# A change to a kernel

A Trainium2 kernel in raw Bass. Each change is traced through the code before it is run; then its result is given, and at the end why.

## The inputs

From the reference program:

~~~python
kernel_name = 'mk_lm_tower_d1_tok_ids256_r4_e03eda'
~~~

The reference program's inputs, by name, type and shape:

~~~text
x: int32 [4, 512]
mask_BSS_b0_1: bool [4, 512, 512]
fside_BSS_rel_dist: float32 [4, 512, 512]
L0_tok_atom_embed: float32 [100, 64]
L0_tok_neighbor_embed: float32 [100, 64]
L0_tok_w_rd: float32 [64]
L0_tok_w1: float32 [128, 64]
L0_tok_b1: float32 [64]
L0_tok_gamma: float32 [64]
L0_tok_beta: float32 [64]
L0_tok_w2: float32 [64, 64]
L0_tok_b2: float32 [64]
L0_attn_pos_phases: float32 [4096, 32]
L0_attn_window_deltas: float32 [5]
L0_attn_mc_w: float32 [64, 64]
L0_attn_mc_b: float32 [64]
L0_attn_hop_w1: float32 [96, 64]
L0_attn_hop_b1: float32 [64]
L0_attn_hop_w2: float32 [64, 132]
L0_attn_hop_b2: float32 [132]
L0_attn_cpe_w: float32 [64, 32]
L0_attn_cpe_b: float32 [32]
L0_attn_ve_w: float32 [64, 64]
L0_attn_ve_b: float32 [64]
L0_attn_kce_w: float32 [64, 64]
L0_attn_kce_b: float32 [64]
L0_attn_ksk_w1: float32 [128, 64]
L0_attn_ksk_b1: float32 [64]
L0_attn_ksk_w2: float32 [64, 32]
L0_attn_ksk_b2: float32 [32]
L0_attn_sg_w1: float32 [64, 32]
L0_attn_sg_b1: float32 [32]
L0_attn_sg_w2: float32 [32, 1]
L0_attn_sg_b2: float32 [1]
L0_attn_ln_g: float32 [64]
L0_attn_ln_b: float32 [64]
L0_attn_out_w: float32 [64, 64]
L0_attn_out_b: float32 [64]
L0_ffn_Wg: float32 [64, 8]
L0_ffn_bg: float32 [8]
L0_ffn_W1: float32 [8, 64, 128]
L0_ffn_b1: float32 [8, 128]
L0_ffn_W2: float32 [8, 128, 64]
L0_ffn_b2: float32 [8, 64]
~~~

## The kernel

This version passes the check below. Parts that the changes do not touch are left out, as marked.

~~~python
from contextlib import ExitStack
import numpy as np
import concourse.bass as bass
from concourse import mybir
F32 = mybir.dt.float32
F32R = mybir.dt.float32r
BF16 = mybir.dt.bfloat16
U8 = mybir.dt.uint8
I8 = mybir.dt.int8
I32 = mybir.dt.int32
ALU = mybir.AluOpType
ACT = mybir.ActivationFunctionType
AX_X = mybir.AxisListType.X
P = 128
B, L, D = 4, 512, 64
NG, NH_ = 2, 2
NC = L // P
ATOMS = 100
PH, H, W = 32, 4, 5
E, HID = 8, 128
SGH = 32
EPS = 1e-5
BIG = 2.0 ** 100
PI = float(np.float32(np.pi))
TWO_PI = 6.283185
C1 = 6.28125
C2 = float(2 * np.pi - 6.28125)
ROUND = 1.5 * 2.0 ** 23
RS_BITS, RS_A, RS_B, RS_C, RS_D = 1595601536.0, -2.42901563461125, 1.2658638376298397, 1.3383844523617254, 1.1492265884538582
MASK_ROWS = 32
BIAS_AT, MASK_AT = D, D + MASK_ROWS
HB = 6
VK = 2 * (2 * D + PH)
EARLY = [("atom_T1", D + 1, ATOMS), ("neigh_T", D, ATOMS), ("w1a_b1", D + 1, D), ("w1b", D, D),
         ("w_rd", D, 1), ("part_id", P, 1), ("pick", B, B)]
FOLD = [("ident", P, P), ("gamma", P, 1), ("beta", P, 1), ("w2_bd", P, P), ("b2_rows", P, D), ("tri", P, P),
        ("half_ones", P, NH_), ("pp_tok", P, NC * PH), ("deltas", P, W), ("kce_T_bd", P, P), ("ksk1c_bd", P, P), ("ksk1c_dup", D, P),
        ("kce_b", D, 1), ("ksk_b1", P, 1), ("vk_bd", P, VK), ("vk_b", P, VK), ("ln_g", P, 1), ("out_bd", P, P),
        ("ln_b", D, P), ("out_w", D, D), ("out_b", P, D)]
LATE = [("pp_T", PH, L), ("hop1x_bd", P, P), ("hop1p", PH, P), ("hop_b1", P, 1), ("ksk1x_bd", P, P),
        ("sg1_bd", P, 2 * SGH), ("sg_b1", 2 * SGH, 1), ("sg2_bd", 2 * SGH, 2), ("sg_b2", P, 1),
        ("ksk2_bd", P, 2 * PH), ("ksk_b2", P, PH), ("hop2c_bd", P, 2 * P), ("hop_b2c", P, P),
        ("hop2w_bd", P, 2 * H), ("hop_b2w", P, H)]
FFN = [("wg_bd", P, 2 * E), ("bg", P, E), ("e_w1", P, E * HID), ("e_w2", P, E * D), ("e_b2", P, D),
       ("tie", P, E)]
ORDER = ("T0 T0 T0 T0 T1 T1 T0 T0 T1 T0 T1 P0 P0 T1 P0 T1 Q0 P0 T1 W0 P0 Q0 P1 Q0 P1 Q0 C0 Q0 Q0 P1 Q0 Q0 P1 C0 "
         "C0 P1 C0 P1 C0 Q1 C0 Q1 C0 Q1 C0 C0 X0 C1 X0 Q1 X0 Q1 Q1 X0 Q1 X0 X0 X0 X0 Q1 X0 C1 C1 X0 C1 X0 C1 "
         "X0 C1 X0 C1 X0 C1 X0 C1 X0 X1 X0 X0 X1 X0 X0 X1 X0 X0 X1 X0 X0 X1 X1 X1 X1 X1 X0 X1 X1 X1 X1 X1 X1 "
         "X1 X1 X1 X1 X1 X1 X1 X1 X1 X1").split()
def follow(stages):
    running = {}
    for name in ORDER:
        if name not in running:
            running[name] = stages[name[0]](int(name[1]))
        next(running[name])
def offsets(table):
    at, out = 0, {}
    for name, rows, cols in table:
        out[name] = (rows, at, at + cols)
        at += cols
    return out, at
def tower(nc, ids, dist, mask, early, folded, late, ffn, mrows, out):
    early_at, early_n = offsets(EARLY)
# ... lines 64 to 66 left out
    with ExitStack() as ctx:
        def sb(name, shape, dt=F32):
            return ctx.enter_context(nc.sbuf_tensor(name, shape, dt))
        def sem(name):
            return ctx.enter_context(nc.semaphore(name))
        bank = [ctx.enter_context(nc.psum_tensor(f"bank{i}", [P, 512], F32)) for i in range(8)]
# ... lines 73 to 76 left out
        def view(tile, table):
            return {k: tile[0:r, a:b] for k, (r, a, b) in table.items()}
        K = view(early_sb, early_at) | view(late_sb, late_at) | view(ffn_sb, ffn_at) | view(fold_sb, fold_at)
        ones = sb("ones", [P, 512])
        invpos = sb("invpos", [P, L])
        w_mean = sb("w_mean", [D + 1, 2])
        w1ac = sb("w1ac", [D + 1, D])
        w1bc = sb("w1bc", [D, D])
        PM = P + NH_
# ... lines 86 to 101 left out
        NA = NC * PH + W
# ... lines 103 to 136 left out
        kph = sb("kph", [P, NG, 2, 8, PH])
        kph_abs = sb("kph_abs", [P, 2, 8, PH])
# ... lines 139 to 159 left out
        q_t = dist_flat[:, 0:1024].rearrange("p (c f i) -> p c f i", f=NH_, i=P)
        k_t = dist_flat[:, 1024:2048].rearrange("p (c f i) -> p c f i", f=NH_, i=P)
        s_m = dist_flat[:, 2048:3072].rearrange("p (a k f i) -> p a k f i", a=2, k=2, i=P)
# ... lines 163 to 197 left out
        S = {n: sem(n) for n in names}
# ... lines 199 to 204 left out
        def v8(t):
            return t.rearrange("p c f d -> p (c f) d")
        def bc(t, n):
            return t.unsqueeze(2).broadcast_to([P, t.shape[1], n])
        def bc_rows(t, n):
            return t.unsqueeze(2).broadcast_to([t.shape[0], t.shape[1], n])
        def rows_bc(t, n):
            return t.unsqueeze(1).broadcast_to([P, n, t.shape[1]])
        def b3(i):
            return bank[i][:, :].rearrange("p (t d) -> p t d", d=D)
        def with_mean(n):
            return bank[5 + 2 * n][:, 0:2 * PM].rearrange("p (c d) -> p c d", d=PM)
        def rows_of(n):
            return with_mean(n)[:, :, 0:P].rearrange("p c (f d) -> p c f d", d=D)
        def means_of(n):
            return with_mean(n)[:, :, P:PM]
        def pair(t, c):
            return t[:, c, :, :].rearrange("p f d -> p (f d)")
        def hid_rows(at):
            return bank[first_bank[at] if at < 3 else hid_bank[at % 3]][:, :]
        def flat(t):
            return t.rearrange("p a b -> p (a b)")
        def values(g):
            return vk[:, g, :, 2 * D:4 * D].rearrange("p c (f d) -> p c f d", d=D)
        @block.sync
        def _(sp):
            sp.dma_start(ids_sb, ids).then_inc(ids_in, 16)
            sp.dma_start(early_sb[:, :], early).then_inc(early_in, 16)
            def load_pair(g):
                at = slice(2 * g * (NC * L // 4), (2 * g + 2) * (NC * L // 4))
                sp.dma_start(mask_in[:, 2 * g:2 * g + 2], mask[:, at].rearrange("p (b c l) -> p b c l", b=2, c=NC)).then_inc(masks_in[g], 16)
                for b in (2 * g, 2 * g + 1):
                    sp.dma_start(dist_sb[:, b], dist[b].rearrange("p (c j) -> p c j", c=NC)).then_inc(dist_in[b], 16)
# ... lines 238 to 255 left out
        def _(pool):
            nc.gpsimd.iota(invpos[:, :], [[1, L]], base=1, channel_multiplier=0,
                           allow_small_or_imprecise_dtypes=True).then_inc(S["pos_set"], 1)
            nc.gpsimd.memset(spin[:, :], 0.5).then_inc(S["spin_set"], 1)
            nc.gpsimd.memset(ones[:, :], 1.0).then_inc(S["ones_set"], 1)
            nc.gpsimd.memset(half_pi[:, :], PI / 2).then_inc(S["ones_set"], 1)
            nc.gpsimd.memset(sq[:, :, D:D + 1], EPS).then_inc(S["ones_set"], 1)
# ... lines 263 to 291 left out
            def project(g):
                if g:
                    yield
                yield
                yield
                yield
                yield
                yield
            def queries(g):
                for _ in range(8):
                    yield
            def chunks(g):
                for _ in range(9):
                    yield
            def weights(g):
                yield
            def experts(g):
                for _ in range(25):
                    yield
            follow({"T": token, "P": project, "Q": queries, "C": chunks, "W": weights, "X": experts})
        @block.scalar
        def _(act):
# ... lines 314 to 348 left out
            def project(g):
# ... lines 350 to 356 left out
                if g:
                    act.wait_ge(S["vk_set"], NC)
                    for c in range(NC):
                        act.wait_ge(S["vk_mm"], NC * g + c + 1)
                        nc.scalar.copy(vk[:, g, c], bank[(3, 0)[c % 2]][:, 0:VK]).then_inc(S["vk_set"], 1)
                    yield
                act.wait_ge(S["hop_mm"], g + 1)
# ... lines 364 to 382 left out
                act.wait_ge(S["vk_set"], NC * (g + 1))
                nc.scalar.activation(kph[:, g, 0].rearrange("p (c f) q -> p c (f q)", f=2), vk[:, g, :, 4 * D:VK],
                                     ACT.Tanh).then_inc(S["kq_tanh"], 1)
                for k in range(2):
                    act.wait_ge(S["center_set"], 2 * g + k + 1)
                    half = flat(t_c[:, g, 4 * k:4 * k + 4])
                    nc.scalar.activation(half, half, ACT.Tanh).then_inc(S["center_tanh"], 1)
                yield
                act.wait_ge(S["st_set"], g + 1)
                nc.scalar.activation(kph[:, g, 1], kph[:, g, 1], ACT.Tanh).then_inc(S["st_tanh"], 1)
                yield
            def queries(g):
                act.wait_ge(S["w_pre"], g + 1)
                nc.scalar.activation(wexp[:], wexp[:], ACT.Exp).then_inc(S["w_exp"], 1)
                yield
                act.wait_ge(S["kq_tanh"], g + 1)
                act.wait_ge(S["st_tanh"], g + 1)
                if g:
                    act.wait_ge(S["k_feat"], 2 * g)
                nc.scalar.activation(kph_abs[:], kph[:, g], ACT.Abs).then_inc(S["kph_abs_set"], 1)
                yield
                act.wait_ge(S["kph_abs_set"], g + 1)
                for k in range(2):
                    for n, src, bias, scale in ((3, kph[:, g, k], None, TWO_PI / 2), (2, kph_abs[:, k], half_pi, -TWO_PI / 2)):
                        ins = nc.scalar.activation(feat[:, g, k, :, n * PH:(n + 1) * PH], src, ACT.Sin, scale=scale,
                                                   **({"bias": bias[:, :]} if bias is not None else {}))
                    ins.then_inc(S["k_feat"], 1)
                yield
                if g:
                    act.wait_ge(S["k_feat"], 2 * g + 1)
                    act.wait_ge(S["gcr_set"], 2)
                    for t in range(2):
                        nc.scalar.mul(feat[:, g, 0, t, D:P], feat[:, g, 0, t, D:P], gcr[:, g, t:t + 1])
# ... lines 416 to 429 left out
                for k in range(2):
                    act.wait_ge(S["th_set"], 2 * g + k + 1)
                    nc.scalar.activation(thn[:, 4 * k:4 * k + 4], th[:, 4 * k:4 * k + 4], ACT.Abs).then_inc(S["tha_set"], 1)
                    if g:
                        act.wait_ge(S["q_sum"], 2 * g)
# ... lines 435 to 444 left out
            def chunks(g):
                for k in range(2):
                    act.wait_ge(S["ktr_mm"], 2 * g + k + 1)
                    if g:
                        act.wait_ge(S["out_mm"], NC * g)
                    nc.scalar.copy(k_t[:, 2 * k:2 * k + 2].rearrange("p c f i -> p (c f i)"),
                                   bank[4 + k][:, :]).then_inc(S["ktr_set"], 1)
                yield
                for k in range(2):
                    act.wait_ge(S["qtr_mm"], 2 * g + k + 1)
                    nc.scalar.copy(q_t[:, 2 * k:2 * k + 2].rearrange("p c f i -> p (c f i)"),
                                   bank[6 + k][:, :]).then_inc(S["qtr_set"], 1)
                yield
# ... lines 458 to 472 left out
            def weights(g):
                act.wait_ge(ffn_in, 32)
                nc.scalar.copy(eb2[picked, 0:D], K["e_b2"][picked, :]).then_inc(S["b2_hi"], 1)
                nc.scalar.copy(w1lo[:, :], rest_in).then_inc(S["w1_hi"], 1)
                nc.scalar.copy(w1hi[:, :], K["e_w1"]).then_inc(S["w1_hi"], 1)
                yield
            def experts(g):
                act.wait_ge(S["x2t_mm"], g + 1)
                nc.scalar.copy(x2_t[:, :], bank[x_bank[g]][:, :]).then_inc(S["x2t_set"], 1)
                yield
                if g == 0:
                    act.wait_ge(S["x2_scaled"], 1)
                    nc.scalar.copy(xhl[:, :, D:2 * D], v8(x2[:])).then_inc(S["x2_hi"], 1)
                yield
                for k in range(2):
                    act.wait_ge(S["xp1_mm"], 2 * g + k + 1)
                    nc.scalar.copy(xp1[g][:, 512 * k:512 * k + 512], bank[x_bank[g] + k][:, :]).then_inc(S["xp1_set"], 1)
                yield
                yield
                for k in range(2):
                    act.wait_ge(S["xp2_mm"], 2 * g + k + 1)
                    nc.scalar.copy(xp2[g][:, 512 * k:512 * k + 512], bank[x_bank[g] + k][:, :]).then_inc(S["xp2_set"], 1)
                yield
                def copy_y(k):
                    act.wait_ge(S["y_mm"], 8 * g + 4 * k + 4)
                    if g:
                        act.wait_ge(S["yt_mm"], k + 1)
                    if g and k:
                        for n in range(2):
                            nc.scalar.copy(y_t[:, k, 2 * P * n:2 * P * (n + 1)], bank[2][:, 2 * P * n:2 * P * (n + 1)]).then_inc(S["y_copied"], 1)
                    else:
                        nc.scalar.copy(y_t[:, k], bank[2][:, :]).then_inc(S["y_copied"], 1)
                for n in range(19):
                    if n == 10:
                        copy_y(0)
                    if n < 16:
                        at = 16 * g + n
                        act.wait_ge(S["hid_mm"], at + 1)
                        if at >= HB:
                            act.wait_ge(S["y_mm"], (at - HB) // 2 + 1)
                        nc.scalar.activation(hid[:, at % HB], hid_rows(at), ACT.Gelu).then_inc(S["hid_set"], 1)
                    if n == 18 and g == 0:
                        copy_y(1)
                    yield
# ... lines 517 to 521 left out
        def _(pe):
            ident = K["ident"]
            def spin_products(n, i):
                for _ in range(n):
                    nc.tensor.matmul(bank[i][:, :], spin[:, 0:P], spin[:, :], start=True, stop=True)
            def fold():
                pe.wait_ge(fold_in, 16)
                nc.tensor.matmul(bank[3][:, 0:P], K["kce_T_bd"], K["ksk1c_bd"], start=True, stop=True)
                nc.tensor.matmul(bank[3][:, P:P + 1], K["ksk1c_dup"], K["kce_b"], start=True, stop=True)
                nc.tensor.matmul(bank[3][:, P + 64:P + 64 + D], K["ln_b"], K["out_w"], start=True,
                                 stop=True).then_inc(S["fold_mm"], 1)
            def token(g):
                if g == 0:
                    def spread(n):
                        nc.tensor.matmul(bank[n][0:ATOMS, :], pick_bf[:, n * ATOMS:(n + 1) * ATOMS], ids_bf[:, :],
                                         start=True, stop=True).then_inc(S["spread_mm"], 1)
                    pe.wait_ge(S["spin_set"], 1)
                    spin_products(7, 7)
                    pe.wait_ge(S["ids_set"], 2)
                    spread(0)
# ... lines 542 to 562 left out
                def rows(f):
                    return bank[4][f * D:(f + 1) * D, :]
# ... lines 565 to 570 left out
                for j in range(NC):
                    for f in range(NH_):
                        b = 2 * g + f
                        if j % 2 == 0:
                            pe.wait_ge(S["dist_masked"], 2 * b + j // 2 + 1)
                        mm = nc.tensor.matmul(rows(f), neigh[:, b, j], dist_sb[:, b, j], start=False,
                                              stop=(j == NC - 1), skip_group_check=True)
                mm.then_inc(S["h1_mm"], 1)
# ... lines 579 to 581 left out
                if g:
                    spin_products(3, 2)
                pe.wait_ge(S["h1_copied"], g + 1)
                if g:
                    pe.wait_ge(S["h1_norm"], g)
                for c in range(NC):
                    mm = nc.tensor.transpose(bank[6][:, c * P:(c + 1) * P], h1_t[:, c * P:(c + 1) * P], ident)
                mm.then_inc(S["h1t_mm"], 1)
                yield
                if g == 0:
                    spin_products(6, 2)
                pe.wait_ge(S["h1_norm"], g + 1)
                if g:
                    pe.wait_ge(S["h_set"], g)
                pe.wait_ge(S["h_mean_set"], g) if g else pe.wait_ge(S["neigh_set"], 2)
                for c in range(NC):
                    mm = nc.tensor.transpose(bank[7][:, c * P:(c + 1) * P], pair(hn, c), ident)
                mm.then_inc(S["hn_mm"], 1)
                yield
                if g == 0:
                    spin_products(3, 2)
                pe.wait_ge(S["f_set"], g + 1)
                pe.wait_ge(S["w2_centred"], 2)
# ... lines 605 to 612 left out
            def project(g):
                pe.wait_ge(late_in, 16)
                if g:
                    pe.wait_ge(S["center_set"], 1)
                    spin_products(14, 2)
                pe.wait_ge(S["x_set"], g + 1)
                if g:
                    spin_products(2, 2)
                    pe.wait_ge(S["gate_read"], g)
                for c in range(NC):
                    mm = nc.tensor.transpose(bank[0][:, c * P:(c + 1) * P], pair(x[:, g], c), ident)
                mm.then_inc(S["xt_mm"], 1)
                yield
                pe.wait_ge(S["fold_set"], 1)
                def joint(c, i):
                    if g:
                        nc.tensor.matmul(bank[i][:, 0:VK], ones[0:1, 0:P], K["vk_b"][0:1, :], start=True, stop=False)
                        pe.wait_ge(S["xt_set"], 2)
                    nc.tensor.matmul(bank[i][:, 0:VK], x_t[:, c * P:(c + 1) * P], K["vk_bd"], start=(g == 0),
                                     stop=True).then_inc(S["vk_mm"], 1)
                def hop_and_gate():
                    pe.wait_ge(S["xt_set"], g + 1)
                    nc.tensor.matmul(bank[1][:, :], K["hop1x_bd"], x_t[:, :], start=False, stop=True).then_inc(S["hop_mm"], 1)
                    if g:
                        pe.wait_ge(S["center_set"], 2 * g)
                    nc.tensor.matmul(bank[2][0:2 * SGH, :], K["sg1_bd"], x_t[:, :], start=True,
                                     stop=True).then_inc(S["sg_mm"], 1)
                def storage():
                    i = ksk_bank[g]
                    nc.tensor.matmul(bank[i][:, :], K["ksk1x_bd"], x_t[:, :], start=True, stop=False)
                    pe.wait_ge(S["cx_set"], g + 1)
                    nc.tensor.matmul(bank[i][:, :], wk_bd[:, :], cx[:, :], start=False, stop=True).then_inc(S["ksk_mm"], 1)
                def last_joints():
                    for c, i in ((2, 3), (3, 0)):
                        pe.wait_ge(S["vk_set"], NC * g + c - 1)
                        joint(c, i)
                if g:
                    pe.wait_ge(S["st_set"], g)
                nc.tensor.matmul(bank[1][:, :], K["hop1p"], K["pp_T"], start=True, stop=False)
                if g == 0:
                    hop_and_gate()
                joint(0, 3)
                joint(1, 0)
                if g:
# ... lines 657 to 660 left out
                    storage()
                    pe.wait_ge(S["h_mean_set"], NG)
                    spin_products(4, 7)
                    pe.wait_ge(S["phi_set"], 1)
                    spin_products(5, 7)
                    pe.wait_ge(S["th_sum"], 2)
                    spin_products(5, 7)
                    pe.wait_ge(S["th_set"], 2)
                    spin_products(6, 7)
                    pe.wait_ge(S["cos_set"], 1)
                    spin_products(3, 7)
                    pe.wait_ge(S["cos_set"], 2)
                    spin_products(7, 7)
                yield
                pe.wait_ge(S["hop_set"], g + 1)
                for c in range(NC):
                    nc.tensor.matmul(bank[1][:, c * 8:(c + 1) * 8], hop_g[:, c * P:(c + 1) * P], K["hop2w_bd"],
                                     start=True, stop=True)
                pe.wait_ge(S["sg_set"], g + 1)
                for c in range(NC):
                    mm = nc.tensor.matmul(bank[1][:, 32 + c * 2:34 + c * 2], sg_g[:, c * P:(c + 1) * P], K["sg2_bd"],
                                          start=True, stop=True)
                mm.then_inc(S["z_mm"], 1)
                if g == 0:
                    storage()
                    last_joints()
                yield
                def center(k, i):
                    for c in (0, 1):
                        mm = nc.tensor.matmul(bank[i][:, c * 256:(c + 1) * 256],
                                              hop_g[:, (2 * k + c) * P:(2 * k + c + 1) * P], K["hop2c_bd"],
                                              start=True, stop=True)
                    mm.then_inc(S["center_mm"], 1)
# ... lines 694 to 706 left out
                for n in range(1, NC):
                    mm = nc.tensor.matmul(bank[0][:, 2 * n:8], ones[:, 0:P], gate[:, g, 0:8 - 2 * n], start=False,
                                          stop=True, skip_group_check=True)
                mm.then_inc(S["gate_mm"], 1)
                yield
            def queries(g):
                for _ in range(8):
                    yield
            def chunks(g):
                pe.wait_ge(S["kang_set"], 8)
                if g == 0:
                    pe.wait_ge(S["h_mean_set"], NG)
                    spin_products(2, 7)
                pe.wait_ge(S["h3_set"], g) if g else pe.wait_ge(S["h1_copied"], NG)
                if g:
                    pe.wait_ge(S["tok_mean_set"], g)
                if g:
                    pe.wait_ge(S["var_read"], g)
                pe.wait_ge(S["k_feat"], 2 * g + 2)
                for k in range(2):
                    for t in range(4):
                        mm = nc.tensor.transpose(bank[4 + k][:, t * P:(t + 1) * P], feat[:, g, 1, 4 * k + t], ident)
                    mm.then_inc(S["ktr_mm"], 1)
                yield
                if g == 0:
                    pe.wait_ge(S["ksk_set"], NG)
                    pe.wait_ge(S["q_cos"], 2)
                    spin_products(2, 7)
                pe.wait_ge(S["q_sum"], 2 * g + 2)
                pe.wait_ge(S["stored_q"], g + 1)
# ... lines 737 to 741 left out
                    pe.wait_ge(S["h_mean_set"], NG)
                for k in range(2):
                    for t in range(4):
                        mm = nc.tensor.transpose(bank[6 + k][:, t * P:(t + 1) * P], feat[:, g, 0, 4 * k + t], ident)
                    mm.then_inc(S["qtr_mm"], 1)
                yield
                def scores(c):
                    at = g * NC + c
                    pe.wait_ge(S["qtr_set"], 2 * g + c // 2 + 1)
                    pe.wait_ge(S["ktr_set"], 2 * g + 2)
                    if g:
                        pe.wait_ge(S["hid_set"], 2)
                    if c:
                        pe.wait_ge(S["s_masked"], 2 * at - 1)
                    lo, hi = slice(0, D), slice(D, P)
                    nc.tensor.matmul(bank[4][:, 0:2 * P], k_t[lo, c, 0], q_t[lo, c].rearrange("p f i -> p (f i)"),
                                     start=True, stop=True).then_inc(S["s_mm"], 1)
                    if c:
                        pe.wait_ge(S["s_masked"], 2 * at)
                    for f in range(NH_):
                        mm = nc.tensor.matmul(bank[5][:, f * P:(f + 1) * P], k_t[hi, c, f], q_t[hi, c, f], start=True, stop=True)
                    mm.then_inc(S["s_mm"], 1)
                def chunk_state(c):
                    pe.wait_ge(S["state_set"], 3 * g + c) if c else pe.wait_ge(S["qtr_set"], 2 * g + 1)
                    if c == 0:
                        pe.wait_ge(S["values_set"], g + 1)
                    nc.tensor.matmul(bank[6][0:D, 0:P], feat[:, g, 1, 2 * c, 0:D], vk[:, g, c, 0:P], start=True, stop=True)
                    for f in range(NH_):
                        mm = nc.tensor.matmul(bank[6][D:P, f * D:(f + 1) * D], feat[:, g, 1, 2 * c + f, D:P],
                                              values(g)[:, c, f], start=True, stop=True)
                    mm.then_inc(S["state_mm"], 1)
                def out_rows(c, f):
                    return bank[7][f * D:(f + 1) * D, c * P:(c + 1) * P]
                def outputs(c):
                    if c == 0:
                        pe.wait_ge(S["qtr_set"], 2 * g + 2)
                    if g == 0 and c == 3:
                        pe.wait_ge(S["center_set"], 2 * NG)
                        spin_products(1, 2)
                    pe.wait_ge(S["s_masked"], 2 * (g * NC + c + 1))
                    if c:
                        pe.wait_ge(S["state_set"], 3 * g + c)
                    for f in range(NH_):
                        nc.tensor.matmul(out_rows(c, f), vk[:, g, c, f * D:(f + 1) * D], s_m[:, c % 2, 0, f],
                                         start=True, stop=False, skip_group_check=True)
                    for f in range(NH_):
                        mm = nc.tensor.matmul(out_rows(c, f), values(g)[:, c, f], s_m[:, c % 2, 1, f],
                                              start=False, stop=(c == 0), skip_group_check=True)
                    if c:
                        for f in range(NH_):
                            mm = nc.tensor.matmul(out_rows(c, f), state[:, c - 1, f * D:(f + 1) * D], q_t[:, c, f],
                                                  start=False, stop=True, skip_group_check=True)
                    mm.then_inc(S["out_mm"], 1)
                scores(0)
                yield
                for c in range(NC):
                    if c + 1 < NC:
                        scores(c + 1)
                        chunk_state(c)
                    outputs(c)
                    if c < NC - 1:
                        yield
                yield
                if g == 0:
                    spin_products(3, 2)
                pe.wait_ge(S["comb_sq"], g + 1)
                for c in range(NC):
                    mm = nc.tensor.matmul(bank[4][:, c * NH_:(c + 1) * NH_], sq_c[:, c * P:(c + 1) * P], K["half_ones"],
                                          start=True, stop=True)
                mm.then_inc(S["var_mm"], 1)
# ... lines 812 to 820 left out
            def weights(g):
                yield
            def experts(g):
                i = x_bank[g]
                if g == 0:
                    spin_products(4, 2)
                    pe.wait_ge(S["var_read"], 1)
                    spin_products(5, 2)
                pe.wait_ge(S["h3_set"], g + 1)
                if g == 0:
                    pe.wait_ge(S["gate_read"], NG)
                    pe.wait_ge(S["st_set"], NG)
                for c in range(NC):
                    mm = nc.tensor.transpose(bank[i][:, c * P:(c + 1) * P], pair(h3[:, g], c), ident)
                mm.then_inc(S["x2t_mm"], 1)
                yield
                if g == 0:
                    spin_products(3, 2)
                pe.wait_ge(S["x2t_set"], g + 1)
                if g:
# ... lines 841 to 846 left out
                if g == 0:
                    spin_products(8, 2)
                    pe.wait_ge(S["x2_scaled"], 1)
                    spin_products(4, 2)
                pe.wait_ge(S["xhl_set"], g + 1)
                f32 = xhl[:].bitcast(F32)
                for n in range(2):
                    for t in range(4):
                        mm = nc.tensor.transpose(bank[i + n][:, t * P:(t + 1) * P], f32[:, 4 * n + t, 0:2 * D], ident)
                    mm.then_inc(S["xp1_mm"], 1)
                yield
                def first_product(n):
                    nc.tensor.matmul(hid_rows(n), w1hi[:, n * HID:(n + 1) * HID], xp1[0][:, 0:512], start=True, stop=False)
                if g == 0:
                    pe.wait_ge(S["w1_hi"], 2)
# ... lines 862 to 904 left out
                def back(n):
                    k, e = n // E, n % E
                    at = 16 * g + n
                    if e == 0:
# ... lines 909 to 911 left out
                        nc.tensor.matmul(bank[2][:, :], eb2[picked, :], xp2[g][picked, k * 512:(k + 1) * 512],
                                         start=True, stop=False)
                    pe.wait_ge(S["hid_set"], at + 2)
                    for j in range(2):
                        mm = nc.tensor.matmul(bank[2][j * D:(j + 1) * D, :], K["e_w2"][:, (e + j) * D:(e + j + 1) * D],
                                              hid[:, (at + j) % HB], start=False, stop=(e == E - 2))
                    mm.then_inc(S["y_mm"], 1)
                def turn(k):
                    pe.wait_ge(S["y_copied"], 2 * g + k + 1)
                    if g == 0:
                        pe.wait_ge(S["state_set"], 3 * NG)
                        pe.wait_ge(S["score_read"], NG)
                        pe.wait_ge(S["tok_mean_set"], NG)
                    for c in range(4):
                        mm = nc.tensor.transpose(bank[turn_bank[g] + k][:, c * P:(c + 1) * P], y_t[:, k, c * P:(c + 1) * P], ident)
                    mm.then_inc(S["yt_mm"], 1)
                def last_turn():
                    pe.wait_ge(S["y_set"], 2)
                    for n in range(2):
                        pe.wait_ge(S["y_copied"], 4 + n)
                        for c in (2 * n, 2 * n + 1):
                            mm = nc.tensor.transpose(bank[5 + n][:, c * P:(c + 1) * P], y_t[:, 1, c * P:(c + 1) * P], ident)
                        mm.then_inc(S["yt_mm"], 1)
# ... lines 935 to 957 left out
        def _(dve):
            steps = [0]
            def link(ins):
                steps[0] += 1
                ins.then_inc(dve_step, 1)
                dve.wait_ge(dve_step, steps[0])
            def magnitude(dst, src):
                return nc.vector.tensor_scalar(dst.bitcast(I32), src.bitcast(I32), 0x7FFFFFFF, None, ALU.bitwise_and)
            def rsqrt(out_ap, n, source=rs_v):
                v, a, u, y = source[:, 0:n], rs_a[:, 0:n], rs_u[:, 0:n], rs_y[:, 0:n]
                link(nc.vector.tensor_scalar(y.bitcast(I32), v.bitcast(I32), -0.5, RS_BITS, ALU.mult, ALU.add))
                link(nc.vector.tensor_tensor(a, y, y, ALU.mult))
                link(nc.vector.tensor_tensor(u, a, v, ALU.mult))
                link(nc.vector.scalar_tensor_tensor(out=a, in0=u, scalar=RS_A, in1=u, op0=ALU.add, op1=ALU.mult))
                link(nc.vector.scalar_tensor_tensor(out=u, in0=a, scalar=RS_C, in1=u, op0=ALU.add, op1=ALU.add))
                link(nc.vector.scalar_tensor_tensor(out=a, in0=a, scalar=RS_B, in1=u, op0=ALU.add, op1=ALU.mult))
                link(nc.vector.scalar_tensor_tensor(out=out_ap, in0=a, scalar=RS_D, in1=y, op0=ALU.add, op1=ALU.mult))
            def variance(squares):
                link(nc.vector.tensor_reduce(rs_v[:, 0:8], squares[:, :, :], AX_X, ALU.add))
# ... lines 977 to 990 left out
                def onehot_rows(n):
                    dve.wait_ge(S["spread_mm"], n + 1)
                    nc.vector.tensor_scalar(onehot[:, n * 512:(n + 1) * 512], bank[n][0:ATOMS, :],
                                            K["part_id"][0:ATOMS, :], None, ALU.is_equal).then_inc(S["onehot_set"], 1)
# ... lines 995 to 1000 left out
            def centred_token_weights():
                halves = K["w2_bd"].rearrange("p (b d) -> p b d", d=D)
                link(nc.vector.tensor_reduce(w2_mean[:, :], halves, AX_X, ALU.add))
                link(nc.vector.tensor_scalar(w2_mean[:, :], w2_mean[:, :], 1.0 / D, None, ALU.mult))
                nc.vector.tensor_tensor(w2c_bd[:, :].rearrange("p (b d) -> p b d", d=D), halves, bc(w2_mean[:, :], D),
                                        ALU.subtract).then_inc(S["w2_centred"], 1)
                link(nc.vector.tensor_reduce(shift[:, 0:1], K["b2_rows"], AX_X, ALU.add))
                link(nc.vector.tensor_scalar(shift[:, 0:1], shift[:, 0:1], 1.0 / D, None, ALU.mult))
                nc.vector.tensor_scalar(b2c_rows[:, :], K["b2_rows"], shift[:, 0:1], None,
                                        ALU.subtract).then_inc(S["w2_centred"], 1)
            def residual(g):
                dve.wait_ge(S["fused_set"], 1)
                dve.wait_ge(S["xt_mm"], g + 1)
                dve.wait_ge(S["h_set"], g + 1)
                dve.wait_ge(S["x_set"], g + 1)
                link(nc.vector.tensor_tensor(v8(x[:, g]), v8(h[:, g]), v8(x[:, g]), ALU.add))
                nc.vector.tensor_tensor(v8(x[:, g]), v8(x[:, g]), rows_bc(row_bias[:, :], 8),
                                        ALU.add).then_inc(S["hx_set"], 1)
            def mask_batch(b):
                dve.wait_ge(dist_in[b], 16)
                dve.wait_ge(S["diag_off"], NC * (b + 1))
                for k in range(2):
                    rows = slice(2 * k, 2 * k + 2)
                    nc.vector.tensor_tensor(dist_sb[:, b, rows], dist_sb[:, b, rows], mask_sb[:, b, rows],
                                            ALU.mult).then_inc(S["dist_masked"], 1)
# ... lines 1026 to 1042 left out
            def centred_values():
                for wide in (K["vk_bd"], K["vk_b"]):
                    blocks = wide[:, 0:4 * D].rearrange("p (k d) -> p k d", d=D)
                    link(nc.vector.tensor_reduce(vk_mean[:, :], blocks, AX_X, ALU.add))
                    link(nc.vector.tensor_scalar(vk_mean[:, :], vk_mean[:, :], -1.0 / D, None, ALU.mult))
                    link(nc.vector.tensor_tensor(blocks, blocks, bc(vk_mean[:, :], D), ALU.add))
            def fused_biases():
                dve.wait_ge(S["fold_mm"], 1)
                link(nc.vector.tensor_tensor(row_bias[:, :], bank[3][:, P + 64:P + 64 + D], K["out_b"], ALU.add))
                link(nc.vector.tensor_reduce(shift[:, 1:2], row_bias[:, :], AX_X, ALU.add))
                link(nc.vector.tensor_scalar(shift[:, 1:2], shift[:, 1:2], 1.0 / D, None, ALU.mult))
                nc.vector.tensor_scalar(row_bias[:, :], row_bias[:, :], shift[:, 1:2], None,
                                        ALU.subtract).then_inc(S["fused_set"], 1)
                nc.vector.tensor_tensor(ksk_bias[:, :], bank[3][:, P:P + 1], K["ksk_b1"], ALU.add)
                nc.vector.tensor_copy(wk_bd[:, :], bank[3][:, 0:P]).then_inc(S["fold_set"], 1)
            def weight_parts():
                link(nc.vector.tensor_scalar(outw_g[:, :], K["out_bd"], K["ln_g"], None, ALU.mult))
                halves = outw_g[:, :].rearrange("p (b d) -> p b d", d=D)
                link(nc.vector.tensor_reduce(out_mean[:, :], halves, AX_X, ALU.add))
                nc.vector.tensor_scalar(out_mean[:, :], out_mean[:, :], 1.0 / D, None, ALU.mult).then_inc(S["out_centred"], 1)
                link(nc.vector.tensor_tensor(shift[:, 0:1], shift[:, 0:1], shift[:, 1:2], ALU.add))
                dve.wait_ge(S["out_centred"], 1)
                nc.vector.tensor_tensor(halves, halves, bc(out_mean[:, :], D), ALU.subtract).then_inc(S["out_centred"], 1)
            def expert_parts():
                dve.wait_ge(S["b2_hi"], 1)
                nc.vector.tensor_tensor(eb2[picked, D:2 * D], K["e_b2"][picked, :], eb2[picked, 0:D].bitcast(F32),
                                        ALU.subtract).then_inc(S["b2_lo"], 1)
                dve.wait_ge(S["w1_hi"], 1)
                nc.vector.tensor_tensor(w1lo[0:MASK_AT, :], rest_in[0:MASK_AT, :], w1lo[0:MASK_AT, :].bitcast(F32),
                                        ALU.subtract).then_inc(S["w1_lo"], 1)
# ... lines 1073 to 1109 left out
            def project(g):
# ... lines 1111 to 1117 left out
                def joint(c, i):
                    dve.wait_ge(S["vk_mm"], NC * g + c + 1)
                    nc.vector.tensor_tensor(vk[:, g, c], bank[i][:, 0:VK], K["vk_b"], ALU.add).then_inc(S["vk_set"], 1)
                if g:
                    yield
# ... lines 1123 to 1158 left out
            def queries(g):
# ... lines 1160 to 1199 left out
                if g == 0:
                    dve.wait_ge(S["k_feat"], 2 * g + 1)
                    dve.wait_ge(S["gcr_set"], g + 1)
                    stored_q = feat[:, g, 0, :, D:P]
# ... lines 1204 to 1238 left out
                    link(ins)
                    for n in range(2):
                        ins = nc.vector.tensor_tensor(feat[:, g, 0, tiles, n * PH:(n + 1) * PH], q_sc[:, n, tiles, 0:PH],
                                                      q_sc[:, n, tiles, PH:2 * PH], ALU.add)
                    ins.then_inc(S["q_sum"], 1)
                yield
            def chunks(g):
                tri2 = K["tri"].unsqueeze(1).broadcast_to([P, 2, P])
                def masked(c):
                    at = g * NC + c
                    for k in range(2):
                        dve.wait_ge(S["s_mm"], 2 * at + k + 1)
                        if at >= 2:
                            dve.wait_ge(S["out_mm"], at - 1)
                        nc.vector.tensor_tensor(s_m[:, c % 2, k], bank[4 + k][:, 0:2 * P].rearrange("p (f l) -> p f l", f=2),
                                                tri2, ALU.mult).then_inc(S["s_masked"], 1)
                def chunk_state(c):
                    dve.wait_ge(S["state_mm"], 3 * g + c + 1)
                    if c == 0:
                        if g:
                            dve.wait_ge(S["out_mm"], NC * g)
                        nc.vector.tensor_copy(state[:, 0], bank[6][:, 0:P]).then_inc(S["state_set"], 1)
                    else:
                        dve.wait_ge(S["state_set"], 3 * g + c)
                        nc.vector.tensor_tensor(state[:, c], bank[6][:, 0:P], state[:, c - 1],
                                                ALU.add).then_inc(S["state_set"], 1)
                yield
                yield
                masked(0)
                yield
                for c in range(1, NC):
                    masked(c)
                    chunk_state(c - 1)
                    yield
                if g:
                    residual(1)
                yield
                dve.wait_ge(S["var_mm"], g + 1)
                variances = rs_v[:, 0:8] if g else rs_q[:, 40:48]
                nc.vector.tensor_scalar(variances, bank[4][:, 0:8], EPS, None, ALU.add).then_inc(S["var_read"], 1)
                dve.wait_ge(S["var_read"], g + 1)
                if g:
                    rsqrt(st_c[:, :], 8)
                else:
                    rsqrt(rs_w[:, :], 48, rs_q)
                    nc.vector.tensor_copy(gcr[:, 1], rs_w[:, 32:40]).then_inc(S["gcr_set"], 1)
                norm = st_c[:, :] if g else rs_w[:, 40:48]
                yield
                for n in range(2):
                    dve.wait_ge(S["attn_mm"], 2 * g + n + 1)
                    factor = norm[:, 4 * n:4 * n + 4].rearrange("p (c f) -> p c f", f=NH_).unsqueeze(3).broadcast_to([P, 2, NH_, D])
                    ins = nc.vector.tensor_tensor(comb[:, 2 * n:2 * n + 2], rows_of(n), factor, ALU.mult)
                link(ins)
# ... lines 1292 to 1302 left out
            def weights(g):
                yield
            def experts(g):
# ... lines 1306 to 1346 left out
                yield
                def output(k, at, count, tiles):
                    dve.wait_ge(S["yt_mm"], count)
                    cols = slice((tiles.start - 4 * k) * P, (tiles.stop - 4 * k) * P)
                    yt = bank[at][:, cols].rearrange("p (c j d) -> p j c d", j=2, d=D)
                    dve.wait_ge(S["y_base"], g + 1)
                    link(nc.vector.tensor_tensor(v8(h[:, g])[:, tiles], yt[:, 1], v8(h[:, g])[:, tiles], ALU.add))
                    nc.vector.tensor_tensor(v8(h[:, g])[:, tiles], yt[:, 0], v8(h[:, g])[:, tiles],
                                            ALU.add).then_inc(S["y_set"], 1)
# ... lines 1356 to 1371 left out
def kernel(x, mask_BSS_b0_1, fside_BSS_rel_dist, L0_tok_atom_embed, L0_tok_neighbor_embed, L0_tok_w_rd, L0_tok_w1,
# ... lines 1373 to 1381 left out
    row = lambda t: np.tile(arr(t)[None, :], (P, 1))
    col = lambda t, n=1: np.tile(arr(t).reshape(-1), n)[:, None]
    def bd(w):
        w = arr(w)
        o = np.zeros((2 * w.shape[0], 2 * w.shape[1]), f)
        o[:w.shape[0], :w.shape[1]] = w
        o[w.shape[0]:, w.shape[1]:] = w
        return o
    def pack(table, parts):
        at, n = offsets(table)
        o = np.zeros((P, n), f)
        for name, (rows, a, b) in at.items():
            o[:rows, a:b] = parts[name]
        return o
# ... lines 1396 to 1405 left out
    parts = {
# ... lines 1407 to 1422 left out
        "ln_g": col(L0_attn_ln_g, 2), "out_bd": bd(L0_attn_out_w), "ln_b": np.tile(col(L0_attn_ln_b), (1, P)),
# ... lines 1424 to 1428 left out
    ffn = pack(FFN, {
        "wg_bd": bd(L0_ffn_Wg), "bg": row(L0_ffn_bg), "e_w1": np.tile(e_w1, (2, 1)),
        "e_w2": arr(L0_ffn_W2).transpose(1, 0, 2).reshape(HID, E * D), "e_b2": e_b2,
        "tie": np.tile(np.arange(E, 0, -1, dtype=f)[None, :], (P, 1))})
# ... lines 1433 to 1442 left out
    args = [nc.dram_tensor(f"in_{k}", a.shape, mybir.dt.from_np(a.dtype), kind="ExternalInput").ap()
            for k, a in arrays.items()]
    out = nc.dram_tensor("out", (B, L, D), F32, kind="ExternalOutput").ap()
# ... lines 1446 to 1449 left out
~~~

## The check

Each version is built for the chip and then run in the instruction-level simulator with its race detector on. The run must end, and the outputs must be finite and agree with the reference within bounds. A version can fail by a data race, a semaphore race, a deadlock, NaN or inf, wrong values, a read of memory that it has not written, or a refusal by the build. The simulator fills memory that was never written with NaN and refuses most reads of bytes that still belong to an earlier tile.

## Change 1, to the kernel above

~~~diff
--- before.py
+++ after.py
@@ -43,8 +43,8 @@
         ("hop2w_bd", P, 2 * H), ("hop_b2w", P, H)]
 FFN = [("wg_bd", P, 2 * E), ("bg", P, E), ("e_w1", P, E * HID), ("e_w2", P, E * D), ("e_b2", P, D),
        ("tie", P, E)]
-ORDER = ("T0 T0 T0 T0 T1 T1 T0 T0 T1 T0 T1 P0 P0 T1 P0 T1 Q0 P0 T1 W0 P0 Q0 P1 Q0 P1 Q0 C0 Q0 Q0 P1 Q0 Q0 P1 C0 "
-         "C0 P1 C0 P1 C0 Q1 C0 Q1 C0 Q1 C0 C0 X0 C1 X0 Q1 X0 Q1 Q1 X0 Q1 X0 X0 X0 X0 Q1 X0 C1 C1 X0 C1 X0 C1 "
+ORDER = ("T0 T0 T0 T0 T1 T1 T0 T0 T1 T0 T1 P0 P0 T1 P0 T1 Q0 P0 T1 W0 P0 Q0 P1 Q0 P1 Q0 Q0 Q0 P1 C0 Q0 Q0 P1 C0 "
+         "Q1 C0 P1 C0 Q1 P1 C0 C0 C0 Q1 C0 C0 X0 C1 X0 Q1 X0 Q1 Q1 X0 Q1 X0 X0 X0 X0 Q1 X0 C1 C1 X0 C1 X0 C1 "
          "X0 C1 X0 C1 X0 C1 X0 C1 X0 X1 X0 X0 X1 X0 X0 X1 X0 X0 X1 X0 X0 X1 X1 X1 X1 X1 X0 X1 X1 X1 X1 X1 X1 "
          "X1 X1 X1 X1 X1 X1 X1 X1 X1 X1").split()
 def follow(stages):
@@ -487,8 +487,11 @@
                 for k in range(2):
                     act.wait_ge(S["xp1_mm"], 2 * g + k + 1)
                     nc.scalar.copy(xp1[g][:, 512 * k:512 * k + 512], bank[x_bank[g] + k][:, :]).then_inc(S["xp1_set"], 1)
-                yield
-                yield
+                    if g == 0 and k == 0:
+                        yield
+                yield
+                if g:
+                    yield
                 for k in range(2):
                     act.wait_ge(S["xp2_mm"], 2 * g + k + 1)
                     nc.scalar.copy(xp2[g][:, 512 * k:512 * k + 512], bank[x_bank[g] + k][:, :]).then_inc(S["xp2_set"], 1)
@@ -626,7 +629,7 @@
                 pe.wait_ge(S["fold_set"], 1)
                 def joint(c, i):
                     if g:
-                        nc.tensor.matmul(bank[i][:, 0:VK], ones[0:1, 0:P], K["vk_b"][0:1, :], start=True, stop=False)
+                        nc.tensor.matmul(bank[i][:, 0:VK], ident[:, 0:1].broadcast_to([P, P]), K["vk_b"], start=True, stop=False)
                         pe.wait_ge(S["xt_set"], 2)
                     nc.tensor.matmul(bank[i][:, 0:VK], x_t[:, c * P:(c + 1) * P], K["vk_bd"], start=(g == 0),
                                      stop=True).then_inc(S["vk_mm"], 1)
@@ -670,7 +673,6 @@
                     pe.wait_ge(S["cos_set"], 1)
                     spin_products(3, 7)
                     pe.wait_ge(S["cos_set"], 2)
-                    spin_products(7, 7)
                 yield
                 pe.wait_ge(S["hop_set"], g + 1)
                 for c in range(NC):
@@ -751,15 +753,14 @@
                     pe.wait_ge(S["ktr_set"], 2 * g + 2)
                     if g:
                         pe.wait_ge(S["hid_set"], 2)
-                    if c:
-                        pe.wait_ge(S["s_masked"], 2 * at - 1)
+                    if c >= 2:
+                        pe.wait_ge(S["s_masked"], 2 * at - 2)
                     lo, hi = slice(0, D), slice(D, P)
-                    nc.tensor.matmul(bank[4][:, 0:2 * P], k_t[lo, c, 0], q_t[lo, c].rearrange("p f i -> p (f i)"),
+                    cols = 2 * P * (c % 2)
+                    nc.tensor.matmul(bank[4][:, cols:cols + 2 * P], k_t[lo, c, 0], q_t[lo, c].rearrange("p f i -> p (f i)"),
                                      start=True, stop=True).then_inc(S["s_mm"], 1)
-                    if c:
-                        pe.wait_ge(S["s_masked"], 2 * at)
                     for f in range(NH_):
-                        mm = nc.tensor.matmul(bank[5][:, f * P:(f + 1) * P], k_t[hi, c, f], q_t[hi, c, f], start=True, stop=True)
+                        mm = nc.tensor.matmul(bank[5][:, cols + f * P:cols + (f + 1) * P], k_t[hi, c, f], q_t[hi, c, f], start=True, stop=True)
                     mm.then_inc(S["s_mm"], 1)
                 def chunk_state(c):
                     pe.wait_ge(S["state_set"], 3 * g + c) if c else pe.wait_ge(S["qtr_set"], 2 * g + 1)
@@ -793,10 +794,12 @@
                                                   start=False, stop=True, skip_group_check=True)
                     mm.then_inc(S["out_mm"], 1)
                 scores(0)
+                scores(1)
                 yield
                 for c in range(NC):
+                    if c + 2 < NC:
+                        scores(c + 2)
                     if c + 1 < NC:
-                        scores(c + 1)
                         chunk_state(c)
                     outputs(c)
                     if c < NC - 1:
@@ -1248,9 +1251,9 @@
                     at = g * NC + c
                     for k in range(2):
                         dve.wait_ge(S["s_mm"], 2 * at + k + 1)
-                        if at >= 2:
+                        if c >= 2 or g:
                             dve.wait_ge(S["out_mm"], at - 1)
-                        nc.vector.tensor_tensor(s_m[:, c % 2, k], bank[4 + k][:, 0:2 * P].rearrange("p (f l) -> p f l", f=2),
+                        nc.vector.tensor_tensor(s_m[:, c % 2, k], bank[4 + k][:, 2 * P * (c % 2):2 * P * (c % 2 + 1)].rearrange("p (f l) -> p f l", f=2),
                                                 tri2, ALU.mult).then_inc(S["s_masked"], 1)
                 def chunk_state(c):
                     dve.wait_ge(S["state_mm"], 3 * g + c + 1)
@@ -1265,10 +1268,12 @@
                 yield
                 yield
                 masked(0)
+                masked(1)
                 yield
                 for c in range(1, NC):
-                    masked(c)
                     chunk_state(c - 1)
+                    if c + 1 < NC:
+                        masked(c + 1)
                     yield
                 if g:
                     residual(1)
~~~

### Trace

1. Inventory, in the diff's order.
 - ORDER: moves C0, Q1 and P1 tokens in its first two lines. Every engine that calls `follow` issues in the new order.
 - Scalar `experts`: moves one yield between the two xp1 copies when g == 0 and keeps a second yield for g == 1.
 - PE `joint`, g == 1: the bias matmul goes from one row of `ones` to `ident[:, 0:1]` broadcast to [P, P], against all rows of `K["vk_b"]`.
 - PE `project(1)`: drops `spin_products(7, 7)`, which wrote bank 7.
 - PE `scores`: banks 4 and 5 gain column halves by c % 2; the waits become one `s_masked >= 2*at - 2` for c >= 2.
 - PE chunk loop: scores(1) issued up front, then scores(c + 2).
 - DVE `masked` and its loop: same halves, out_mm guard `c >= 2 or g`, masked(1) issued early.

2. Token counts. Old first line holds C0 twice and new holds it twice. Second line up to the first X0 holds C0 seven times, P1 twice and Q1 three times in both versions. Totals are C0 9, P1 6, P0 5, Q1 8, so no generator is overrun. This count is unchanged.

3. New relative order. The tail of line 1 has `P1 Q0 P1 Q0 Q0 Q0 P1 C0 Q0 Q0 P1 C0`, so P1 calls 1 to 4 and C0 calls 1 and 2 are there. Line 2 starts `Q1 C0 P1 C0 Q1 P1 C0 C0 C0 Q1`. So Q1 call 1, C0 call 3, P1 call 5, C0 call 4, Q1 call 2, P1 call 6. Formerly P1 calls 5 and 6 both came before Q1 call 1. Question: does any engine's Q1 call 2 need its own P1 call 6?

4. Scalar queries(1), call 1: `wait_ge(S["w_pre"], 2)`, the Exp, yield. Call 2: `act.wait_ge(S["kq_tanh"], g + 1)` and `act.wait_ge(S["st_tanh"], g + 1)`, both to 2, then Abs of `kph[:, 1]`. The printed increment of st_tanh is the Tanh of `kph[:, g, 1]`, in the last segment of Scalar `project`, before its final yield.

5. Which P1 call holds that segment? Lines 350 to 356 and 364 to 382 are left out, so the yields are not all visible, but the passing kernel fixes the count. Six calls to project(1) need at least six yields, else `next` raises. With more than six, the last segment would never be issued and the old wait `st_tanh >= 2` could not be met. So project(1) has exactly six, and the st Tanh is in call 6. The same reasoning puts project(0)'s in P0 call 5, which the order still places before Q0 call 2.

6. Running the Scalar queue: after P0, st_tanh is 1. It then issues Q1 call 1, C0 call 3 (nothing visible or the left-out part), P1 call 5, C0 call 4, then Q1 call 2. There it waits for st_tanh >= 2. The instruction that makes it 2 is later on the same in-order queue, in P1 call 6. The Trainium skill's PSUM page says the ScalarE queue is strict FIFO, so nothing moves ahead of the wait. Scalar stops for ever, on every schedule. DVE and PE then stall on var_mm and comb_sq.

7. Experts yields. g == 0: yield after k = 0, then yield after the loop, two. g == 1: none inside, yield, then the `if g` yield, two. The count agrees with the former two, and xp1 waits are unchanged.

8. Bias matmul. The stationary is [128, 128] with element [k, m] = ident[k, 0], which is 1 only for k = 0. The product is row 0 of vk_b for every output row, the former value. Contraction is 128 on both sides, moving width VK = 2*(128 + 32) = 320, within one bank. `ident` arrives with fold_in, which PE waited for in `fold`; vk_b's rows are finite, from the loads.

9. The removed spin product used bank 7 only as a scratch and increments nothing; no wait goes with it.

10. Column halves. c = 0 uses 0:256, c = 1 uses 256:512, c = 2 returns to 0:256. scores(2) at g = 0 waits s_masked >= 2, both halves of masked(0). c = 3 waits 4, masked(1). At g = 1, at = 6 waits 10, masked(0) of the second pair. Byte reuse is ordered.

11. s_m reuse. g = 0, masked(0), masked(1) need no guard; masked(2) waits out_mm >= 1. g = 1, at = 4 waits 3 (outputs(2) read s_m[:, 0]), at = 5 waits 4, at = 7 waits 6. Right values. No cycle: PE issues scores(2), chunk_state(0), outputs(0); scores(2) needs only masked(0), and DVE then takes state_mm 1 before masked(2).

12. Banks, not bytes. scores(1) writes bank 4 columns 256:512 with no wait after scores(0), while DVE's masked(0) reads bank 4 columns 0:256 once s_mm >= 1. Nothing orders the two. The Trainium skill's PSUM page says a TensorE write and a VectorE read in one bank and quadrant at once collide even on disjoint columns. The old code held PE back with s_masked for each bank. So this is a real hazard in C0 call 3, before the stall in program order, but it depends on the two overlapping in time and on the detector judging by bank.

13. Weighing. The Scalar self-wait follows from printed lines and the forced yield count, and holds on every schedule. The bank 4 and 5 overlap is possible and could be reported earlier. The certain fault ranks first: the run is forecast to hang with Scalar at `st_tanh >= 2`, with a bank conflict as the second possibility.

Verdict before the run: it deadlocks (chance of passing: 4 in 100).

### Result

The version failed with a data race.

~~~text
PsumBankConflict: PSUM bank conflict (core 0): DVE READ(bank4) and the earlier PE WRITE(bank4) both use PSUM bank 4, partitions 0-31, and nothing orders them: the earlier instruction is PE instruction #209 and engine DVE is only synchronized with PE instructions through #206.
Prior Instruction I-720 :  PE Matmult wait:S[ktr_set]>=2 out=[dt.float32@bank4_set+256:[[512, 128], [1, 256]]] in=[dt.float32@dist_sb_set+256:[[8192, 64], [1, 256]], dt.float32@dist_sb_set+1280:[[8192, 64], [1, 128]]] start_tensor_calc=True stop_tensor_calc=True tile_size=(64, 128) tile_position=(0, 0)  update:S[s_mm]++1
Current Instruction I-1592 : DVE TensorTensor wait:S[s_mm]>=1 out=[dt.float32@dist_sb_set+2048:[[8192, 128], [1, 256]]] in=[dt.float32@bank4_set:[[512, 128], [1, 256]], dt.float32@fold_sb_set+322:[[1996, 128], [0, 2], [1, 128]]] op=AluOpType.mult  update:S[s_masked]++1
~~~

## Trying a fix

Step 12 found it: PE #209 is scores(1) writing bank4 columns 256 on, I-1592 is masked(0), synchronized only through #206. Each PE write needs the previous chunk's `s_masked`, per bank. Step 6's `st_tanh` self-wait remains behind it, so the last P1 must precede the second Q1.

~~~diff
--- before.py
+++ after.py
@@ -45,5 +45,5 @@
        ("tie", P, E)]
 ORDER = ("T0 T0 T0 T0 T1 T1 T0 T0 T1 T0 T1 P0 P0 T1 P0 T1 Q0 P0 T1 W0 P0 Q0 P1 Q0 P1 Q0 Q0 Q0 P1 C0 Q0 Q0 P1 C0 "
-         "Q1 C0 P1 C0 Q1 P1 C0 C0 C0 Q1 C0 C0 X0 C1 X0 Q1 X0 Q1 Q1 X0 Q1 X0 X0 X0 X0 Q1 X0 C1 C1 X0 C1 X0 C1 "
+         "Q1 C0 P1 C0 P1 Q1 C0 C0 C0 Q1 C0 C0 X0 C1 X0 Q1 X0 Q1 Q1 X0 Q1 X0 X0 X0 X0 Q1 X0 C1 C1 X0 C1 X0 C1 "
          "X0 C1 X0 C1 X0 C1 X0 C1 X0 X1 X0 X0 X1 X0 X0 X1 X0 X0 X1 X0 X0 X1 X1 X1 X1 X1 X0 X1 X1 X1 X1 X1 X1 "
          "X1 X1 X1 X1 X1 X1 X1 X1 X1 X1").split()
@@ -754,10 +754,12 @@
                     if g:
                         pe.wait_ge(S["hid_set"], 2)
-                    if c >= 2:
-                        pe.wait_ge(S["s_masked"], 2 * at - 2)
+                    if c:
+                        pe.wait_ge(S["s_masked"], 2 * at - 1)
                     lo, hi = slice(0, D), slice(D, P)
                     cols = 2 * P * (c % 2)
                     nc.tensor.matmul(bank[4][:, cols:cols + 2 * P], k_t[lo, c, 0], q_t[lo, c].rearrange("p f i -> p (f i)"),
                                      start=True, stop=True).then_inc(S["s_mm"], 1)
+                    if c:
+                        pe.wait_ge(S["s_masked"], 2 * at)
                     for f in range(NH_):
                         mm = nc.tensor.matmul(bank[5][:, cols + f * P:cols + (f + 1) * P], k_t[hi, c, f], q_t[hi, c, f], start=True, stop=True)
~~~

Each write to bank 4 or 5 now follows the DVE read of the previous chunk there. No cycle appears: scores(3) waits for masked(2), which needs outputs(0), issued before it. Early scores and column halves stay. Scalar issues the second st Tanh before waiting for it. The remaining risk is the early first Q1, whose DVE lines are left out; a pass is likelier than not. Chance of passing: 77 in 100.

The patched version passed the check.

The run confirms that both edits together end with right values; it was not run on a chip. Neither edit was run alone, so the hang is not shown. The patch cures the conflict, but gives up writing one column half while DVE reads the other. `scores(0)` gets no new wait and needs none: in group 0 no chunk comes before it, and in group 1 PE has already waited for `s_masked` to reach 8 in `outputs(3)` of group 0.

## Why change 1 failed

The Trainium skill's PSUM page decides it: two engines may not use one bank and quadrant unordered, even at disjoint columns. Before the change, `s_masked >= 2 * at - 1` and `2 * at` kept PE behind the DVE reads of banks 4 and 5. A chip would be exposed too: the page reports error status 1004 and wrong data on overlap. Whether these two overlap in time was not run.

The trace in hindsight. Step 13 went wrong, in ranking. Step 12 had the exact pair and placed it "before the stall in program order", then discounted it as depending "on the two overlapping in time and on the detector judging by bank". The message shows a check of ordering, by bank.

The order of events was also on the page. Scalar's printed ktr and qtr copies are C0 calls 1 and 2, `scores(1)` is in C0 call 3, and Scalar's bad wait comes only in Q1 call 2. Scalar could therefore feed the colliding matmuls before it stalled, so a fault that "holds on every schedule" was not thereby the first to occur.

Step 12 also traced only one pair. Bank 5, which step 13 names without tracing it, has the same hazard, and neither step saw that `scores(2)` waits only for `masked(0)` while `masked(1)` reads the other half.

The hang of steps 4 to 6 follows from the printed lines and the yield count, but no run showed it. The patched version removes it by putting P1 call 6 before Q1 call 2.

To carry over. When a change lets two engines work in one PSUM bank, for instance by splitting it into column halves, check that each access by one engine is ordered against every access by another engine to the same bank and 32-partition quadrant, reads included, not only to the same columns. When two faults are found, place each in every engine's issue order before ranking them.
